# A change to a kernel

A Trainium2 kernel in raw Bass. Each change is traced through the code before it is run; then its result is given, and at the end why.

## The inputs

The reference program's inputs, by name, type and shape:

~~~text
x: float32 [8, 128, 256]
ctx_2048: float32 [8, 128, 256]
mask_BxS2_bk0: bool [8, 128]
g_xattn: float32 [4]
g_ffn: float32 [4]
L0_xattn_Wq: float32 [256, 256]
L0_xattn_Wk: float32 [256, 256]
L0_xattn_Wv: float32 [256, 256]
L0_ffn_w_gate: float32 [1024, 256]
L0_ffn_w_up: float32 [1024, 256]
L0_ffn_w_down: float32 [256, 1024]
L1_xattn_ln_w: float32 [256]
L1_xattn_ln_b: float32 [256]
L1_xattn_wq: float32 [2048, 256]
L1_xattn_wq_scale: float32 []
L1_xattn_q_in_scale: float32 [256]
L1_xattn_wqx: float32 [2048, 256]
L1_xattn_wqx_scale: float32 []
L1_xattn_qx_in_scale: float32 [256]
L1_xattn_wk: float32 [1024, 256]
L1_xattn_wk_scale: float32 []
L1_xattn_k_in_scale: float32 [256]
L1_xattn_wv: float32 [1024, 256]
L1_xattn_wv_scale: float32 []
L1_xattn_v_in_scale: float32 [256]
L1_xattn_w_kv_x: float32 [2048, 256]
L1_xattn_qln_w: float32 [128]
L1_xattn_qln_b: float32 [128]
L1_xattn_kln_w: float32 [128]
L1_xattn_kln_b: float32 [128]
L1_xattn_qxln_w: float32 [128]
L1_xattn_qxln_b: float32 [128]
L1_xattn_kxln_w: float32 [128]
L1_xattn_kxln_b: float32 [128]
L1_xattn_wproj: float32 [256, 4096]
L1_xattn_proj_w_scale: float32 []
L1_xattn_proj_in_scale: float32 []
L1_xattn_proj_smooth: float32 [4096]
L1_ffn_ln1_w: float32 [256]
L1_ffn_ln2_w: float32 [256]
L1_ffn_Wq: float32 [256, 256]
L1_ffn_Wk: float32 [256, 256]
L1_ffn_Wv: float32 [256, 256]
L1_ffn_Wo: float32 [256, 256]
L1_ffn_A: float32 [256, 16]
L1_ffn_B: float32 [16, 1024]
L1_ffn_W_in_base: float32 [1024, 256]
L1_ffn_W_up_base: float32 [1024, 256]
L1_ffn_W_down: float32 [256, 1024]
L2_xattn_Wq: float32 [256, 256]
L2_xattn_bq: float32 [256]
L2_xattn_Wkv: float32 [256, 512]
L2_xattn_bkv: float32 [512]
L2_xattn_Wp: float32 [256, 256]
L2_xattn_bp: float32 [256]
L2_ffn_gate_w: float32 [256, 8]
L2_ffn_w1: float32 [8, 256, 128]
L2_ffn_b1: float32 [8, 128]
L2_ffn_w2: float32 [8, 128, 256]
L2_ffn_b2: float32 [8, 256]
L2_ffn_shared_w1: float32 [256, 256]
L2_ffn_shared_b1: float32 [256]
L2_ffn_shared_w2: float32 [256, 256]
L2_ffn_shared_b2: float32 [256]
L3_ffn_SU_ug: float32 [256]
L3_ffn_SU_dp: float32 [1024]
L3_ffn_Wscale_ug: float32 [2048]
L3_ffn_Wscale_dp: float32 [256]
L3_ffn_W_up: float32 [1024, 256]
L3_ffn_W_gate: float32 [1024, 256]
L3_ffn_W_down: float32 [256, 1024]
~~~

## The kernel

This version passes the check below. Parts that the changes do not touch are left out, as marked.

~~~python
from contextlib import ExitStack
import concourse.bass as bass
from concourse import mybir
ALU = mybir.AluOpType
ACT = mybir.ActivationFunctionType
AX = mybir.AxisListType
F32 = mybir.dt.float32
BF16 = mybir.dt.bfloat16
U8 = mybir.dt.uint8
U16 = mybir.dt.uint16
P = 128
NB = 8
D = 256
KC = D // P
G = 2
STEPS = NB // G
FF = 1024
FC = FF // P
MAGIC = 1.5 * 2.0 ** 23
NEG = -1.0e30
class Flag:
    def __init__(self, sem, per=1):
        self.sem, self.per, self.base = sem, per, 0
    def at(self, i, g, k=0):
        return self.nth(i, G * k + g)
    def nth(self, i, n):
        return i * (G * self.per) + (self.base + n + 1)
class StepFlag(Flag):
    def at(self, i, k=0):
        return i * self.per + (self.base + k + 1)
class Chain:
    def __init__(self, eng, sem):
        self.eng, self.sem, self.n = eng, sem, 0
    def link(self, ins):
        ins.then_inc(self.sem, 1)
        self.n += 1
        self.eng.wait_ge(self.sem, self.n)
# ... lines 38 to 48 left out
def program(nc, t, out, layers=8):
    with ExitStack() as ctx:
        def sb(name, shape, dt=F32):
            return ctx.enter_context(nc.sbuf_tensor(name, shape, dt))
        def sem(name):
            return ctx.enter_context(nc.semaphore(name))
        def flag(name, per=1):
            return Flag(sem(name), per)
        def step_flag(name, per=1):
            return StepFlag(sem(name), per)
        X = sb("X", [P, NB, D])
# ... lines 60 to 64 left out
        small = sb("small", [P, G, 96])
        eps5 = sb("eps5", [P, 1])
        minus_half = sb("minus_half", [P, 96])
        ident = sb("ident", [P, P])
# ... lines 69 to 74 left out
        ctxT = sb("ctxT", [P, G, KC, P])
        PS = ctx.enter_context(nc.psum_tensor("PS", [P, NB, 512], F32))
        def bank(g, n):
            return PS[:, 4 * g + n, :]
# ... lines 79 to 83 left out
        def view(tile, at, *shape, dt=F32):
            n = 1
            for s in shape:
                n *= s
            words = n * (2 if dt in (BF16, U16) else 4) // 4
            v = tile[:, at:at + words]
            if dt != F32:
                v = v.bitcast(dt)
            names = ["a", "b", "c", "d", "e"][:len(shape)]
            if len(shape) > 1:
                v = v.rearrange(f"p ({' '.join(names)}) -> p {' '.join(names)}", **dict(zip(names, shape)))
            return v, at + words
# ... lines 96 to 104 left out
        ctx_read = [sem(f"ctx_read{g}") for g in range(G)]
        ctx_base = [0]
        def ctx_loaded(eng, i, g):
            eng.wait_ge(ctx_in[g], i * 16 + 16 * (ctx_base[0] + 1))
# ... lines 109 to 113 left out
        x_done = flag("x_done")
# ... lines 115 to 118 left out
        def norm_vector(dve, ch, i, again=None):
# ... lines 120 to 123 left out
            for g in range(G):
                b = i * G + g
                dve.wait_ge(rstd_ready.sem, rstd_ready.at(i, g))
                normed = nc.vector.tensor_scalar(xn[:, g, :], X[:, b, :], moments[:, g, 0:1], rstd[:, g, :],
# ... lines 128 to 131 left out
                else:
                    normed.then_inc(xn_ready.sem, 1)
        def norm_gpsimd(pool, ch, i):
            for g in range(G):
                pool.wait_ge(stats_ready.sem, stats_ready.at(i, g))
                ch.link(nc.gpsimd.tensor_tensor(rstd[:, g, :], moments[:, g, 1:2], eps5[:], ALU.add))
                nc.gpsimd.tensor_tensor(rstd[:, g, :], rstd[:, g, :], minus_half[:, 0:1],
                                        ALU.pow).then_inc(rstd_ready.sem, 1)
# ... lines 140 to 145 left out
        def norm_scalar(act, i):
            for g in range(G):
                act.wait_ge(xnT_done.sem, xnT_done.at(i, g))
                nc.scalar.copy(xT[:, :, g, :], bank(g, 0)[:, 0:D].rearrange("p (k t) -> p k t", k=KC)).then_inc(xT_ready.sem, 1)
        def rsqrt_vector(ch, x, n):
            y, z = root[:, 0, 0:n], root[:, 1, 0:n]
            i32 = mybir.dt.int32
            ch.link(nc.vector.tensor_single_scalar(y.bitcast(i32), x.bitcast(i32), 1, ALU.arith_shift_right))
            ch.link(nc.vector.tensor_scalar(y.bitcast(i32), y.bitcast(i32), -1.0, float(0x5F3759DF), ALU.mult, ALU.add))
            for step in range(3):
                ch.link(nc.vector.scalar_tensor_tensor(z, y, -0.5, y, ALU.mult, ALU.mult))
                ch.link(nc.vector.tensor_tensor(z, z, x, ALU.mult))
                ch.link(nc.vector.scalar_tensor_tensor(y, z, 1.5, y, ALU.add, ALU.mult))
            return y
# ... lines 160 to 170 left out
        HA, DA = 32, 8
        TA = HA // 4
        wA_q, n_ = view(early, 0, KC, D)
        wA_kv, n_ = view(early, n_, KC, 2 * D)
# ... lines 175 to 199 left out
        def ctx_sync(sp, i):
            for g in range(G):
                sp.wait_ge(ctx_read[g], i + (ctx_base[0] + 1))
                sp.dma_start(ctxT[:, g], t["ctxT"][:, :, i * G + g, :]).then_inc(ctx_in[g], 16)
        def A_tensor(pe, i):
            norm_tensor(pe, i)
            for g in range(G):
# ... lines 207 to 211 left out
                last.then_inc(ctx_read[g], 1)
# ... lines 213 to 224 left out
            def weigh(r):
                g, half = divmod(r, 2)
                for j in range(4):
                    pe.wait_ge(A_exp.sem, A_exp.nth(i, 4 * r + j))
                    for m in range(4):
                        h = 4 * half + m + TA * j
                        last = nc.tensor.matmul(bank(1, g)[:, (DA + 1) * h:(DA + 1) * (h + 1)], A_[r % 2]["p"][:, j, m, :],
                                                A_[g]["v1"][:, h, :], start=True, stop=True)
                last.then_inc(A_pv.sem, 1)
            for r in range(4):
                g, half = divmod(r, 2)
# ... lines 236 to 238 left out
                for j in range(4):
                    if r:
                        pe.wait_ge(A_exp.sem, A_exp.nth(i, 4 * r - 4 + j))
# ... lines 242 to 244 left out
                        last = nc.tensor.matmul(bank(0, j)[:, m * P:(m + 1) * P], A_[g]["kT"][rows, tt, :],
                                                A_[g]["qT"][rows, tt, :], start=True, stop=True)
# ... lines 247 to 250 left out
        def A_scalar(act, ch, i):
            norm_scalar(act, i)
            for g in range(G):
                act.wait_ge(A_qkv.sem, A_qkv.at(i, g))
                nc.scalar.activation(A_[g]["sq"][:, 0, :], bank(g, 1)[:, 0:D], ACT.Square)
                nc.scalar.activation(A_[g]["sq"][:, 1, :], bank(g, 2)[:, 0:D], ACT.Square).then_inc(A_sq.sem, 1)
            for n, name in enumerate(("qT", "kT")):
                for g in range(G):
                    act.wait_ge(A_turned.sem, A_turned.at(i, g, 2 * n))
                    nc.scalar.copy(A_[g][name][:, 0:4, :].rearrange("p a b -> p (a b)"), bank(g, 2 * n)).then_inc(A_turned_act.sem, 1)
            for r in range(4):
                if r >= 2:
                    act.wait_ge(A_pv.sem, A_pv.nth(i, r - 2))
                for j in range(4):
                    act.wait_ge(A_scores.sem, A_scores.nth(i, 4 * r + j))
                    nc.scalar.activation(A_[r % 2]["p"][:, j].rearrange("p a b -> p (a b)"), bank(0, j), ACT.Exp,
                                         scale=DA ** -0.5).then_inc(A_exp.sem, 1)
        def A_gpsimd(pool, ch, i):
            norm_gpsimd(pool, ch, i)
        def A_vector(dve, ch, i):
# ... lines 271 to 275 left out
                ch.link(nc.vector.tensor_reduce(small[:, g, 0:2 * HA], A_[g]["sq"].rearrange("p a (h d) -> p (a h) d", d=DA), AX.X, ALU.add))
# ... lines 277 to 288 left out
            for g in range(G):
                b = i * G + g
                dve.wait_ge(A_pv.sem, A_pv.nth(i, 2 * g + 1))
# ... lines 292 to 298 left out
        def add_to_x(dve, ch, b, res, scale):
            nc.vector.scalar_tensor_tensor(X[:, b, :], res, scale, X[:, b, :], ALU.mult, ALU.add).then_inc(x_done.sem, 1)
        SUB.append((ctx_sync, A_tensor, A_scalar, A_gpsimd, A_vector))
        WPROJ = 16384
        n_ = WPROJ
# ... lines 304 to 309 left out
        n_ = 1536
# ... lines 311 to 362 left out
        def B_tensor(pe, i):
# ... lines 364 to 375 left out
            for g in range(G):
                pe.wait_ge(B_qT.sem, B_qT.at(i, g))
                for w, at in ((0, 2), (1, 0)):
                    for n in range(2):
                        for k in range(KC):
                            last = nc.tensor.matmul(bank(g, at + n), B_[g]["qT"][:, k, :], qB[w][:, k, n * 512:(n + 1) * 512],
                                                    start=k == 0, stop=k == KC - 1)
                last.then_inc(B_gateup.sem, 1)
            for g in range(G):
                pe.wait_ge(B_h.sem, B_h.at(i, g))
                for a in range(FC):
                    last = nc.tensor.transpose(banks(g, 2)[:, a * P:(a + 1) * P], B_[g]["h2"][:, a * P:(a + 1) * P], ident[:])
# ... lines 388 to 404 left out
        def B_scalar(act, ch, i):
            norm_scalar(act, i)
            for g in range(G):
                act.wait_ge(B_qturned.sem, B_qturned.at(i, g))
                nc.scalar.copy(B_[g]["qT"].rearrange("p a b -> p (a b)"), bank(g, 0)[:, 0:P].bitcast(BF16)).then_inc(B_qT.sem, 1)
            for g in range(G):
                act.wait_ge(B_gateup.sem, B_gateup.at(i, g))
                nc.scalar.activation(B_[g]["silu"], banks(g, 2), ACT.Silu, scale=small[:, g, 4:5]).then_inc(B_silu.sem, 1)
            for g in range(G):
                act.wait_ge(B_hturned.sem, B_hturned.at(i, g))
                nc.scalar.copy(B_[g]["hT"].rearrange("p a b -> p (a b)"), banks(g, 2)).then_inc(B_hT.sem, 1)
            for g in range(G):
                act.wait_ge(B_hqturned.sem, B_hqturned.at(i, g))
                nc.scalar.copy(B_[g]["hqT"].rearrange("p a b -> p (a b)"), bank(g, 2).bitcast(BF16)).then_inc(B_hqT.sem, 1)
        def B_gpsimd(pool, ch, i):
            norm_gpsimd(pool, ch, i)
        def quantize(ch, g, src, scaled, whole, norm, done, at, scales):
            s = small[:, g, at:at + 1]
            r = small[:, g, at + 1:at + 2]
            ch.link(nc.vector.tensor_reduce(s, src, AX.X, ALU.max, apply_absolute_value=True))
            ch.link(nc.vector.tensor_scalar(s, s, norm, 1e-5, ALU.mult, ALU.max))
            ch.link(nc.vector.reciprocal(r, s))
            ch.link(nc.vector.tensor_scalar(r, r, 127.0 * norm, None, ALU.mult))
            ch.link(nc.vector.tensor_scalar(scaled, src, r, MAGIC, ALU.mult, ALU.add))
            scales()
            nc.vector.tensor_scalar(whole, scaled, MAGIC, 127.0, ALU.subtract, ALU.min).then_inc(done, 1)
        def B_vector(dve, ch, i):
# ... lines 432 to 439 left out
            for g in range(G):
# ... lines 441 to 443 left out
                for s in (4, 2, 1):
                    a = h.rearrange("p (o two s) -> p o two s", two=2, s=s * P)
                    b = h2.rearrange("p (o two s) -> p o two s", two=2, s=s * P)
                    add = nc.vector.tensor_tensor(b[:, :, 0, :], a[:, :, 0, :], a[:, :, 1, :], ALU.add)
# ... lines 448 to 457 left out
                    ch.link(nc.vector.tensor_scalar(small[:, g, 11:12], small[:, g, 10:11], gates[:, 1, 0:1], None, ALU.mult))
                quantize(ch, g, banks(g, 0), B_[g]["h"], B_[g]["hq"], 1.0 / 32, B_hq.sem, 8, scales)
            for g in range(G):
                dve.wait_ge(B_down.sem, B_down.at(i, g))
                add_to_x(dve, ch, i * G + g, bank(g, 3)[:, 0:D], small[:, g, 11:12])
        SUB.append((None, B_tensor, B_scalar, B_gpsimd, B_vector))
        HC, KVH, DC = 16, 8, 128
        ROUNDS = 8
        wC, n_ = {}, 0
        for name, a, w in (("q", KC, 2048), ("qx", KC, 2048), ("k", KC, 1024), ("v", KC, 1024), ("kvx", KC, 2048), ("proj", 32, D)):
            wC[name], n_ = view(late, n_, a, w)
            if name != "proj":
                LOADS[2].append((wC[name], "C_" + name))
        col = sb("C_col", [P, 52])
# ... lines 472 to 491 stand in the diff
        C_rstd2 = flag("C_rstd2")
# ... lines 493 to 501 stand in the diff
        C_p = flag("C_p", ROUNDS)
        C_pturned = flag("C_pturned", ROUNDS)
        C_pT = flag("C_pT", ROUNDS)
        C_o = flag("C_o", ROUNDS)
        C_cat = flag("C_cat", ROUNDS)
# ... lines 507 to 516 stand in the diff
            at = 0
            for name in ("q", "qx", "k", "kvx"):
                w = wC[name] if name != "kvx" else wC[name][:, :, 0:1024]
                heads = w.shape[2] // DC
                for k in range(KC):
                    v = w[:, k, :].rearrange("p (h d) -> p h d", d=DC)
                    c = centre[:, at:at + heads]
                    ch.link(nc.vector.tensor_reduce(c, v, AX.X, ALU.add))
                    ch.link(nc.vector.tensor_scalar(c, c, 1.0 / DC, None, ALU.mult))
                    ch.mark(nc.vector.tensor_tensor(v, v, c.unsqueeze(2).broadcast_to([P, heads, DC]), ALU.subtract))
                    at += heads
            nc.vector.memset(root[:, 0, :], 1.0).then_inc(C_prepared, 1)
        BEFORE[2, 4] = C_before_vector
        BEFORE[2, 1] = lambda pe, ch: pe.wait_ge(C_prepared, 1)
        def to_fp8(ch, y, m, t, out):
            ch.link(nc.vector.tensor_single_scalar(m.bitcast(U16), y.bitcast(U16), 0x7F80, ALU.bitwise_and))
            ch.link(nc.vector.tensor_scalar(m, m, 2.0 ** -6, 1.5 * 2.0 ** 20, ALU.max, ALU.mult))
            ch.link(nc.vector.tensor_tensor(t, y, m, ALU.add))
            return nc.vector.tensor_tensor(out, t, m, ALU.subtract)
        def C_vector(dve, ch, i):
# ... lines 537 to 543 left out
                                        ALU.subtract, ALU.mult).then_inc(xn_ready.sem, 1)
            for g in range(G):
                c = C_[g]
                dve.wait_ge(xT_ready.sem, xT_ready.at(i, g))
                for n in range(4):
                    for k in range(KC):
                        at = n * KC + k
                        last = nc.vector.tensor_scalar(c["t_in"][:, at * P:(at + 1) * P], xT[:, k, g, :], inv[:, at:at + 1], 448.0,
                                                       ALU.mult, ALU.min)
                ch.link(last)
                ch.link(nc.vector.tensor_scalar(c["y_in"], c["t_in"], -448.0, None, ALU.max))
                ch.link(to_fp8(ch, c["y_in"], c["m_in"], c["t_in"], c["t_in"]))
                for n in range(4):
                    for k in range(KC):
# ... lines 558 to 613 stand in the diff
                for k in range(KC):
# ... lines 615 to 716 stand in the diff
        wD = {}
        for name, a, w in (("q", KC, 512), ("k", KC, 512), ("v", KC, D), ("o", KC, D), ("a", KC, 16)):
            wD[name], n_ = view(early, n_, a, w)
            LOADS["3 attention"].append((wD[name], "D_" + name))
        wD["b"], n_ = view(early, n_, FF)
        LOADS["3 attention"].append((wD["b"][0:16, :], "D_b"))
        n_ = 0
        for name, a, w in (("in", KC, FF), ("up", KC, FF), ("down", FC, D)):
            wD[name], n_ = view(late, n_, a, w)
            LOADS[3].append((wD[name], "D_" + name))
        LATE_4 = n_
        D_col = sb("D_col", [P, 4])
        D_mask = sb("D_mask", [P, P])
        D_mask4 = sb("D_mask4", [P, 4, P], BF16)
# ... lines 731 to 733 left out
        D_ = [{} for _ in range(G)]
        for g in range(G):
            w, n_ = work[:, g, :], 0
            D_[g]["p"], n_ = view(w, n_, 16, P)
            D_[g]["pT"], n_ = view(w, n_, 16, P)
# ... lines 739 to 742 left out
        n_ = 5888
        D_oT = sb("D_oT", [P, KC, G, P])
        D_aoT, _ = view(work[:, 0, :], 0, KC, G * P)
        D_mod, _ = view(work[:, 0, :], 512, D)
        D_prod, _ = view(work[:, 0, :], 768, D)
        D_silu, _ = view(work[:, 1, :], 0, FC, D)
        D_m, _ = view(work[:, 1, :], 2048, FC, D)
# ... lines 750 to 782 left out
        def D_vector(dve, ch, i):
            def again(g):
                nc.vector.tensor_tensor_reduce(D_[g]["xb"], xn[:, g, :], xn[:, g, :], 1.0 / D, 0.0, ALU.mult, ALU.add,
# ... lines 786 to 790 left out
            for g in range(G):
                dve.wait_ge(D_scores.sem, D_scores.at(i, g))
                mx = small[:, g, 0:16]
                s = PS[:, 4 * g:4 * g + 4, :].rearrange("p j (t k) -> p (j t) k", t=4)
                ch.link(nc.vector.tensor_reduce(mx, s, AX.X, ALU.max))
                nc.vector.tensor_scalar(mx, mx, -DD ** -0.5, None, ALU.mult).then_inc(D_max.sem, 1)
            for g in range(G):
                dve.wait_ge(D_pturned.sem, D_pturned.at(i, g))
                s = PS[:, 4 * g:4 * g + 4, :].rearrange("p j x -> p (j x)")
                nc.vector.tensor_copy(D_[g]["pT"].rearrange("p a b -> p (a b)"), s).then_inc(D_pT.sem, 1)
            for g in range(G):
                dve.wait_ge(D_pv.sem, D_pv.at(i, g))
                ch.link(nc.vector.reciprocal(small[:, g, 32:48], small[:, g, 16:32]))
# ... lines 804 to 812 left out
            nc.vector.tensor_tensor(D_m.rearrange("p a b -> p (a b)"), D_silu.rearrange("p a b -> p (a b)"),
                                    PS[:, 4:8, :].rearrange("p j x -> p (j x)"), ALU.mult).then_inc(D_ms_ready.sem, 1)
# ... lines 815 to 818 left out
        def D_gpsimd(pool, ch, i):
            norm_gpsimd(pool, ch, i)
            for g in range(G):
                pool.wait_ge(D_ms.sem, D_ms.at(i, g))
                ch.link(nc.gpsimd.tensor_tensor(rstd[:, g, :], moments[:, g, 1:2], eps6[:], ALU.add))
                nc.gpsimd.tensor_tensor(rstd[:, g, :], rstd[:, g, :], minus_half[:, 0:1], ALU.pow).then_inc(D_rstd2.sem, 1)
        def D_scalar(act, ch, i):
            for g in range(G):
                act.wait_ge(xnT_done.sem, xnT_done.at(i, g))
                for m, dst in enumerate((xT, x2T)):
                    for k in range(KC):
                        last = nc.scalar.activation(dst[:, k, g, :], bank(g, 0)[:, k * P:(k + 1) * P], ACT.Copy,
                                                    scale=D_col[:, 2 * m + k:2 * m + k + 1])
                last.then_inc(xT_ready.sem, 1)
            for g in range(G):
                act.wait_ge(D_qkv.sem, D_qkv.at(i, g))
                nc.scalar.copy(D_[g]["v"], bank(g, 3)[:, 0:D])
                nc.scalar.copy(D_[g]["qk"].rearrange("p a b -> p (a b)"), banks(g, 1)).then_inc(D_qkvs.sem, 1)
            for g in range(G):
                act.wait_ge(D_max.sem, D_max.at(i, g))
                for n in range(16):
                    last = nc.scalar.activation(D_[g]["p"][:, n, :], bank(g, n // 4)[:, (n % 4) * P:(n % 4 + 1) * P], ACT.Exp,
                                                scale=DD ** -0.5, bias=small[:, g, n:n + 1], accum_out=small[:, g, 16 + n:17 + n])
                last.then_inc(D_exp.sem, 1)
            for g in range(G):
                act.wait_ge(D_oturned.sem, D_oturned.at(i, g))
                nc.scalar.copy(D_oT[:, :, g, :], bank(g, 1)[:, 0:D].rearrange("p (k t) -> p k t", k=KC)).then_inc(D_oTs.sem, 1)
            act.wait_ge(D_ao.sem, D_ao.at(i))
            nc.scalar.copy(D_aoT.rearrange("p a b -> p (a b)"), bank(0, 2)).then_inc(D_aos.sem, 1)
# ... lines 848 to 850 left out
            nc.scalar.activation(D_silu.rearrange("p a b -> p (a b)"), PS[:, 0:4, :].rearrange("p j x -> p (j x)"), ACT.Silu).then_inc(D_silus.sem, 1)
# ... lines 852 to 885 left out
                    last = nc.tensor.matmul(bank(g, 0)[:, h * DD:(h + 1) * DD], D_[g]["pT"][:, n, :], D_[g]["v"][:, h * DD:(h + 1) * DD],
                                            start=True, stop=True)
# ... lines 888 to 924 left out
        HE, DE, TE = 16, 16, 8
        ROWS = 64
        n_ = LATE_4
# ... lines 928 to 931 left out
        E_bias, n_ = view(late, n_, 4 * D)
        LOADS[4].append((E_bias, "E_bias"))
        LATE_5 = n_
        E_kT, _ = view(early, 0, TE, NB * P, dt=BF16)
        E_vs = sb("E_vs", [P, 2, D])
        E_v, _ = view(work[:, 0, :], 4096, NB, D)
        E_vq, _ = view(work[:, 1, :], 5120, NB, D, dt=BF16)
# ... lines 939 to 979 left out
        def E_before_tensor(pe, ch):
            pe.wait_ge(x_done.sem, 4 * NB)
            with pe.Fori(0, STEPS) as i:
# ... lines 983 to 987 left out
                for g in range(G):
                    pe.wait_ge(E_kstack.sem, E_kstack.at(i, g))
                    for tt in range(TE):
                        last = nc.tensor.transpose(bank(g, 1).bitcast(BF16)[:, tt * P:(tt + 1) * P],
                                                   E_[g]["stack"][:, 2 * tt:2 * tt + 2].rearrange("p a b c -> p (a b c)"), ident_b[:])
                        if tt == 0:
                            last.then_inc(ctx_read[g], 1)
# ... lines 995 to 1007 left out
        def E_before_vector(dve, ch):
# ... lines 1009 to 1032 left out
            nc.vector.tensor_reduce(vm, E_v.rearrange("p b d -> p d b"), AX.X, ALU.max, apply_absolute_value=True).then_inc(E_vmax, 1)
# ... lines 1034 to 1037 left out
            nc.vector.tensor_scalar(E_vq, E_v, MAGIC, MAGIC, ALU.add, ALU.subtract).then_inc(E_prepared, 1)
# ... lines 1039 to 1042 left out
        def E_tensor(pe, i):
# ... lines 1044 to 1055 left out
            def scores(u):
                h, g = divmod(u, G)
                if h == 0:
                    pe.wait_ge(E_qTs.sem, E_qTs.at(i, g))
                else:
                    pe.wait_ge(E_exp.sem, E_exp.nth(i, u - G))
                r = slice(ROWS * (h % 2), ROWS * (h % 2) + ROWS)
                for n in range(2):
                    last = nc.tensor.matmul(bank(g, 2 + n), E_[g]["qT"][r, h // 2, :], E_kT[r, h // 2, n * 512:(n + 1) * 512],
                                            start=True, stop=True)
                last.then_inc(E_scores.sem, 1)
            def turn(u):
                g = u % G
                pe.wait_ge(E_pb.sem, E_pb.nth(i, u))
                if u >= G:
                    pe.wait_ge(E_pT.sem, E_pT.nth(i, u - G))
# ... lines 1072 to 1074 left out
            def weigh(u):
                h, g = divmod(u, G)
                pe.wait_ge(E_pT.sem, E_pT.nth(i, u))
                for b in range(NB):
                    last = nc.tensor.matmul(bank(g, 0)[:, h * DE:(h + 1) * DE], E_[g]["pT"][:, b, :], E_vq[:, b, h * DE:(h + 1) * DE],
                                            start=b == 0, stop=b == NB - 1)
                last.then_inc(E_pv.sem, 1)
# ... lines 1082 to 1101 left out
        def E_scalar(act, ch, i):
            norm_scalar(act, i)
            for g in range(G):
                act.wait_ge(E_qturned.sem, E_qturned.at(i, g))
                nc.scalar.copy(E_[g]["qT"].rearrange("p a b -> p (a b)"), bank(g, 0).bitcast(BF16)).then_inc(E_qTs.sem, 1)
            def turn(u):
                g = u % G
                act.wait_ge(E_pturned.sem, E_pturned.nth(i, u))
                if u >= G:
                    act.wait_ge(E_pv.sem, E_pv.nth(i, u - G))
                nc.scalar.copy(E_[g]["pT"].rearrange("p a b -> p (a b)"), bank(g, 1).bitcast(BF16)).then_inc(E_pT.sem, 1)
            for u in range(HE * G):
                h, g = divmod(u, G)
                act.wait_ge(E_max.sem, E_max.nth(i, u))
                if u >= G:
                    act.wait_ge(E_pb.sem, E_pb.nth(i, u - G))
                nc.scalar.activation(E_[g]["e"], banks(g, 2), ACT.Exp, scale=small[:, g, h:h + 1],
                                     bias=small[:, g, 48 + h:49 + h], accum_out=small[:, g, 64 + h:65 + h]).then_inc(E_exp.sem, 1)
# ... lines 1120 to 1122 left out
            for g in range(G):
                act.wait_ge(E_oturned.sem, E_oturned.at(i, g))
                nc.scalar.copy(E_[g]["oT"].rearrange("p a b -> p (a b)"), bank(g, 1)[:, 0:D]).then_inc(E_oTs.sem, 1)
        def E_vector(dve, ch, i):
# ... lines 1127 to 1139 left out
            def maximum(h, g):
                dve.wait_ge(E_scores.sem, E_scores.at(i, g, h))
                ch.link(nc.vector.tensor_reduce(small[:, g, 80:81], banks(g, 2), AX.X, ALU.max))
                nc.vector.tensor_scalar(small[:, g, 48 + h:49 + h], small[:, g, 80:81], small[:, g, 32 + h:33 + h],
                                        5.541263545158426, ALU.mult, ALU.add).then_inc(E_max.sem, 1)
            for u in range(G):
                maximum(0, u)
            for u in range(HE * G):
                h, g = divmod(u, G)
                dve.wait_ge(E_exp.sem, E_exp.nth(i, u))
                if u >= G:
                    dve.wait_ge(E_pturned.sem, E_pturned.nth(i, u - G))
                nc.vector.tensor_scalar(E_[g]["pb"], E_[g]["e"], MAGIC, MAGIC, ALU.add, ALU.subtract).then_inc(E_pb.sem, 1)
# ... lines 1153 to 1166 left out
        n_ = LATE_5
# ... lines 1168 to 1177 left out
        F_h, _ = view(work[:, 0, :], 0, 10, D)
# ... lines 1179 to 1242 left out
        def F_scalar(act, ch, i):
# ... lines 1244 to 1247 left out
            for n in range(5):
                act.wait_ge(F_hidden.sem, F_hidden.at(i, n))
                for m in range(2):
                    last = nc.scalar.activation(F_h[:, 2 * n + m, :], HIDDEN[n % 4][:, m * D:(m + 1) * D], ACT.Gelu,
                                                bias=F_col[:, 2 * n + m:2 * n + m + 1])
# ... lines 1253 to 1297 left out
        G_on, n_ = view(work[:, 0, :], 4096, NB, P)
        G_off, n_ = view(work[:, 0, :], n_, NB, P)
        LOADS[6].append((G_mask8[:], "G_mask"))
        G_valid = sb("G_valid", [P, NB])
        G_ = [{} for _ in range(G)]
# ... lines 1303 to 1316 left out
        def G_before_vector(dve, ch):
            flat = lambda v: v.rearrange("p a b -> p (a b)")
# ... lines 1319 to 1328 left out
        def G_vector(dve, ch, i):
            norm_vector(dve, ch, i)
            for g in range(G):
                b = i * G + g
                dve.wait_ge(G_scores.sem, G_scores.at(i, g))
                s, mx = G_[g]["s"], small[:, g, 0:1]
# ... lines 1335 to 1354 left out
                nc.scalar.copy(G_[g]["pT"], bank(g, 1)[:, 0:P]).then_inc(G_pT.sem, 1)
# ... lines 1356 to 1369 left out
                nc.tensor.matmul(bank(g, 2)[:, 0:D], G_[g]["pT"], G_[g]["v"], start=True, stop=True).then_inc(G_o.sem, 1)
        SUB.append((G_sync, G_tensor, G_scalar, B_gpsimd, G_vector))
        n_ = LATE_7
# ... lines 1373 to 1376 left out
        H_row, n_ = view(late, n_, D)
# ... lines 1378 to 1383 left out
        H_rT, _ = view(work[:, 0, :], 0, KC, D)
        H_silu, _ = view(work[:, 0, :], 512, FC, D)
        H_h, _ = view(work[:, 0, :], 2560, FC, D)
        H_h2, _ = view(work[:, 1, :], 0, FC, D)
        H_yT, _ = view(work[:, 1, :], 2048, FC, D)
# ... lines 1389 to 1478 left out
        def _(sp):
# ... lines 1480 to 1533 left out
        def _(pool):
# ... lines 1535 to 1546 left out
        def _(act):
# ... lines 1548 to 1551 left out
        def _(pe):
# ... lines 1553 to 1558 left out
        def _(dve):
# ... lines 1560 to 1642 left out
~~~

## The check

Each version is built for the chip and then run in the instruction-level simulator with its race detector on. The run must end, and the outputs must be finite and agree with the reference within bounds. A version can fail by a data race, a semaphore race, a deadlock, NaN or inf, wrong values, a read of memory that it has not written, or a refusal by the build. The simulator fills memory that was never written with NaN and refuses most reads of bytes that still belong to an earlier tile. The race detector takes semaphore waits and drains, with what follows from them, as order. Queue order serves between TensorE's matmuls and transposes, except in the row-tile case below; on another engine it does not order a compute instruction's write after an earlier compute instruction's read, whatever the distance. It also counts as data races, when nothing orders them, two engines on one PSUM bank and 32-partition quadrant, reads included; two matmuls from different row tiles of one tiling mode into one bank and quadrant; and two Pool instructions in which different Q7 cores both read or both write the same 16 partitions, the cores being counted from each operand's start partition. A wait on an engine's compute instruction covers its earlier compute instructions. Most reads of SBUF or PSUM bytes last written under another tensor's name are refused, padding included.

## Change 1, to the kernel above

~~~diff
--- before.py
+++ after.py
@@ -472,20 +472,21 @@
         c_ln_w, c_ln_b, c_in, c_head, c_smooth = col[:, 0:2], col[:, 2:4], col[:, 4:12], col[:, 12:20], col[:, 20:52]
         inv = sb("C_inv", [P, 40])
         scalar = sb("C_scalar", [P, 6])
-        square = sb("C_square", [P, 3])
+        square = sb("C_square", [P, 2, 8])
         out_scale = sb("C_out_scale", [P, 1])
         LOADS[2] += [(col[:], "C_col"), (scalar[:], "C_scalar")]
         centre = sb("C_centre", [P, 96])
         C_ = [{} for _ in range(G)]
         for g in range(G):
             w, n_ = work[:, g, :], 0
-            for name in ("kn", "qn", "kT", "qT", "v", "cat", "p", "pT"):
+            for name in ("kn", "qn", "kT", "qT", "cat", "p", "pT"):
                 C_[g][name], n_ = view(w, n_, 4, P)
             C_[g]["t"], n_ = view(w, n_, 4, P)
             C_[g]["y"], n_ = view(w, n_, 4, P, dt=BF16)
             C_[g]["m"], n_ = view(w, n_, 4, P, dt=BF16)
-            C_[g]["xs"], n_ = view(w, n_, 4, KC, P)
-            C_[g]["t_in"], _ = view(w, 6 * 512, 8 * P)
+            C_[g]["v"], n_ = view(w, n_, 2, 4, P)
+            C_[g]["xs"] = sb(f"C_xs{g}", [P, 4, KC, P])
+            C_[g]["t_in"], _ = view(w, 5 * 512, 8 * P)
             C_[g]["y_in"], _ = view(w, 0, 8 * P, dt=BF16)
             C_[g]["m_in"], _ = view(w, 512, 8 * P, dt=BF16)
         C_stats2 = flag("C_stats2")
@@ -493,9 +494,13 @@
         C_xs = flag("C_xs")
         C_kvq = flag("C_kvq", ROUNDS)
         C_sq = flag("C_sq", ROUNDS)
+        C_v = flag("C_v", ROUNDS // 2)
+        C_sd = flag("C_sd", ROUNDS)
         C_kqn = flag("C_kqn", ROUNDS)
-        C_kqturned = flag("C_kqturned", ROUNDS)
-        C_kqT = flag("C_kqT", ROUNDS)
+        C_kturned = flag("C_kturned", ROUNDS // 2)
+        C_kT = flag("C_kT", ROUNDS // 2)
+        C_qturned = flag("C_qturned", ROUNDS)
+        C_qT = flag("C_qT", ROUNDS)
         C_scores = flag("C_scores", ROUNDS)
         C_max = flag("C_max", ROUNDS)
         C_exp = flag("C_exp", ROUNDS)
@@ -507,10 +512,24 @@
         C_out = flag("C_out")
         WEIGHT_USERS.update({(2, 4), (2, 2)})
         C_prepared = sem("C_prepared")
+        KBANK, VBANK, QBANK, TBANK, SBANK, PBANK, OBANK, OUTBANK = range(NB)
+        heads4 = lambda n: PS[:, n, :].rearrange("p (h d) -> p h d", h=4)
+        over_head = lambda v: v.unsqueeze(2).broadcast_to([P, 4, P])
+        flat = lambda v: v.rearrange("p a b -> p (a b)")
+        def in_turn(stages):
+            units = [(g, r) for r in range(ROUNDS) for g in range(G)]
+            for n in range(len(units) + max(lag for lag, _ in stages)):
+                for lag, stage in stages:
+                    if 0 <= n - lag < len(units):
+                        stage(*units[n - lag])
         def C_before_vector(dve, ch):
             ch.mark(nc.vector.reciprocal(inv[:, 0:8], c_in))
             ch.mark(nc.vector.reciprocal(inv[:, 8:40], c_smooth))
-            ch.link(nc.vector.tensor_tensor(square[:], scalar[:, 0:3], scalar[:, 0:3], ALU.mult))
+            ch.link(nc.vector.memset(square[:].rearrange("p a b -> p (a b)"), 1.0))
+            for cross, at, n in ((0, 0, 0), (1, 0, 1), (0, 4, 2)):
+                sq, w_ln, scale = square[:, cross, at:at + 4], c_head[:, 4 * cross + at // 2:4 * cross + at // 2 + 1], scalar[:, n:n + 1]
+                ch.link(nc.vector.tensor_scalar(sq, sq, scale, scale, ALU.mult, ALU.mult))
+                ch.link(nc.vector.tensor_tensor(w_ln, w_ln, scale, ALU.mult))
             ch.link(nc.vector.tensor_scalar(square[:], square[:], 1.0 / DC, None, ALU.mult))
             ch.link(nc.vector.tensor_tensor(out_scale[:], scalar[:, 4:5], scalar[:, 5:6], ALU.mult))
             ch.link(nc.vector.tensor_tensor(out_scale[:], out_scale[:], gates[:, 0, 1:2], ALU.mult))
@@ -558,56 +577,46 @@
                         at = n * KC + k
                         last = nc.vector.tensor_scalar(c["xs"][:, n, k, :], c["t_in"][:, at * P:(at + 1) * P], c_in[:, at:at + 1], None, ALU.mult)
                 last.then_inc(C_xs.sem, 1)
-            for r in range(ROUNDS):
-                cross, half = r // 4, r % 2
-                for g in range(G):
-                    c = C_[g]
-                    dve.wait_ge(C_sq.sem, C_sq.at(i, g, r))
-                    ss = small[:, g, 0:8]
-                    if half == 0:
-                        nc.vector.tensor_reduce(ss[:, 4:8], c["kn"], AX.X, ALU.add)
-                    ch.link(nc.vector.tensor_reduce(ss[:, 0:4], c["qn"], AX.X, ALU.add))
-                    n = 8 if half == 0 else 4
-                    ch.link(nc.vector.tensor_scalar(ss[:, 0:4], ss[:, 0:4], square[:, cross:cross + 1], 1e-5, ALU.mult, ALU.add))
-                    if half == 0:
-                        ch.link(nc.vector.tensor_scalar(ss[:, 4:8], ss[:, 4:8], square[:, 2:3] if not cross else 1.0 / DC, 1e-5,
-                                                        ALU.mult, ALU.add))
-                    rs = rsqrt_vector(ch, ss[:, 0:n], n)
-                    ch.link(nc.vector.tensor_scalar(rs[:, 0:4], rs[:, 0:4], scalar[:, cross:cross + 1], None, ALU.mult))
-                    if half == 0 and not cross:
-                        ch.link(nc.vector.tensor_scalar(rs[:, 4:8], rs[:, 4:8], scalar[:, 2:3], None, ALU.mult))
-                    if half == 0:
-                        nc.vector.tensor_tensor(c["kn"], bank(g, 0).rearrange("p (h d) -> p h d", h=4),
-                                                rs[:, 4:8].unsqueeze(2).broadcast_to([P, 4, P]), ALU.mult)
-                    nc.vector.tensor_tensor(c["qn"], bank(g, 2).rearrange("p (h d) -> p h d", h=4),
-                                            rs[:, 0:4].unsqueeze(2).broadcast_to([P, 4, P]), ALU.mult).then_inc(C_kqn.sem, 1)
-                for g in range(G):
-                    dve.wait_ge(C_scores.sem, C_scores.at(i, g, r))
-                    mx = small[:, g, 8:12]
-                    ch.link(nc.vector.tensor_reduce(mx, bank(g, 2).rearrange("p (h d) -> p h d", h=4), AX.X, ALU.max))
-                    nc.vector.tensor_scalar(mx, mx, -DC ** -0.5, None, ALU.mult).then_inc(C_max.sem, 1)
-                for g in range(G):
-                    c = C_[g]
-                    dve.wait_ge(C_exp.sem, C_exp.at(i, g, r))
-                    ch.link(nc.vector.reciprocal(small[:, g, 16:20], small[:, g, 12:16]))
-                    nc.vector.tensor_tensor(c["p"], c["p"], small[:, g, 16:20].unsqueeze(2).broadcast_to([P, 4, P]),
-                                            ALU.mult).then_inc(C_p.sem, 1)
-                for g in range(G):
-                    c = C_[g]
-                    dve.wait_ge(C_o.sem, C_o.at(i, g, r))
-                    smooth = inv[:, 8 + 4 * r:12 + 4 * r].unsqueeze(2).broadcast_to([P, 4, P])
-                    ch.link(nc.vector.tensor_tensor(c["t"], bank(g, 1).rearrange("p (h d) -> p h d", h=4), smooth, ALU.mult))
-                    ch.link(nc.vector.tensor_scalar(c["y"], c["t"], 448.0, -448.0, ALU.min, ALU.max))
-                    to_fp8(ch, c["y"], c["m"], c["t"], c["cat"]).then_inc(C_cat.sem, 1)
+            def normed(g, r):
+                c, rs = C_[g], small[:, g, 0:8]
+                dve.wait_ge(C_sd.sem, C_sd.at(i, g, r))
+                if r % 2 == 0:
+                    nc.vector.tensor_tensor(c["kn"], heads4(KBANK), over_head(rs[:, 4:8]), ALU.mult)
+                nc.vector.tensor_tensor(c["qn"], heads4(QBANK), over_head(rs[:, 0:4]), ALU.mult).then_inc(C_kqn.sem, 1)
+            def largest(g, r):
+                mx = small[:, g, 8:12]
+                dve.wait_ge(C_scores.sem, C_scores.at(i, g, r))
+                ch.link(nc.vector.tensor_reduce(mx, heads4(SBANK), AX.X, ALU.max))
+                nc.vector.tensor_scalar(mx, mx, -DC ** -0.5, None, ALU.mult).then_inc(C_max.sem, 1)
+            def probabilities(g, r):
+                c = C_[g]
+                dve.wait_ge(C_exp.sem, C_exp.at(i, g, r))
+                ch.link(nc.vector.reciprocal(small[:, g, 16:20], small[:, g, 12:16]))
+                nc.vector.tensor_tensor(c["p"], c["p"], over_head(small[:, g, 16:20]), ALU.mult).then_inc(C_p.sem, 1)
+            def rounded(g, r):
+                c = C_[g]
+                dve.wait_ge(C_o.sem, C_o.at(i, g, r))
+                ch.link(nc.vector.tensor_tensor(c["t"], heads4(OBANK), over_head(inv[:, 8 + 4 * r:12 + 4 * r]), ALU.mult))
+                ch.link(nc.vector.tensor_scalar(c["y"], c["t"], 448.0, -448.0, ALU.min, ALU.max))
+                to_fp8(ch, c["y"], c["m"], c["t"], c["cat"]).then_inc(C_cat.sem, 1)
+            in_turn([(2, largest), (2, probabilities), (0, normed), (3, rounded)])
             for g in range(G):
                 dve.wait_ge(C_out.sem, C_out.at(i, g))
-                add_to_x(dve, ch, i * G + g, bank(g, 3)[:, 0:D], out_scale[:])
+                add_to_x(dve, ch, i * G + g, PS[:, OUTBANK, g * D:(g + 1) * D], out_scale[:])
         def C_gpsimd(pool, ch, i):
             norm_gpsimd(pool, ch, i)
             for g in range(G):
                 pool.wait_ge(C_stats2.sem, C_stats2.at(i, g))
                 ch.link(nc.gpsimd.tensor_tensor(rstd[:, g, :], moments[:, g, 1:2], eps5[:], ALU.add))
                 nc.gpsimd.tensor_tensor(rstd[:, g, :], rstd[:, g, :], minus_half[:, 0:1], ALU.pow).then_inc(C_rstd2.sem, 1)
+            def deviations(g, r):
+                n = 8 if r % 2 == 0 else 4
+                rs = small[:, g, 0:n]
+                pool.wait_ge(C_sq.sem, C_sq.at(i, g, r))
+                ch.link(nc.gpsimd.tensor_tensor(rs, rs, square[:, r // 4, 0:n], ALU.mult))
+                ch.link(nc.gpsimd.tensor_tensor(rs, rs, eps5[:, 0:1].broadcast_to([P, n]), ALU.add))
+                nc.gpsimd.tensor_tensor(rs, rs, minus_half[:, 0:n], ALU.pow).then_inc(C_sd.sem, 1)
+            in_turn([(0, deviations)])
         def C_scalar(act, ch, i):
             for g in range(G):
                 act.wait_ge(xnT_done.sem, xnT_done.at(i, g))
@@ -615,102 +624,118 @@
                     last = nc.scalar.activation(xT[:, k, g, :], bank(g, 0)[:, k * P:(k + 1) * P], ACT.Identity,
                                                 scale=c_ln_w[:, k:k + 1], bias=c_ln_b[:, k:k + 1])
                 last.then_inc(xT_ready.sem, 1)
-            for r in range(ROUNDS):
-                cross, half = r // 4, r % 2
-                flat = lambda v: v.rearrange("p a b -> p (a b)")
-                for g in range(G):
-                    c = C_[g]
-                    act.wait_ge(C_kvq.sem, C_kvq.at(i, g, r))
-                    if half == 0:
-                        nc.scalar.activation(flat(c["kn"]), bank(g, 0), ACT.Square)
-                        nc.scalar.activation(flat(c["v"]), bank(g, 1), ACT.Copy, scale=scalar[:, 3:4] if not cross else 1.0)
-                    nc.scalar.activation(flat(c["qn"]), bank(g, 2), ACT.Square).then_inc(C_sq.sem, 1)
-                for g in range(G):
-                    c = C_[g]
-                    act.wait_ge(C_kqturned.sem, C_kqturned.at(i, g, r))
-                    h = 4 * cross
-                    if half == 0:
-                        nc.scalar.activation(flat(c["kT"]), bank(g, 0), ACT.Identity, scale=c_head[:, h + 2:h + 3], bias=c_head[:, h + 3:h + 4])
-                    nc.scalar.activation(flat(c["qT"]), bank(g, 1), ACT.Identity, scale=c_head[:, h:h + 1],
-                                         bias=c_head[:, h + 1:h + 2]).then_inc(C_kqT.sem, 1)
-                for g in range(G):
-                    c = C_[g]
-                    act.wait_ge(C_max.sem, C_max.at(i, g, r))
+            def squares(g, r):
+                c, cross, half = C_[g], r // 4, r % 2
+                act.wait_ge(C_kvq.sem, C_kvq.at(i, g, r))
+                if half == 0:
                     for h in range(4):
-                        last = nc.scalar.activation(c["p"][:, h, :], bank(g, 2)[:, h * P:(h + 1) * P], ACT.Exp, scale=DC ** -0.5,
-                                                    bias=small[:, g, 8 + h:9 + h], accum_out=small[:, g, 12 + h:13 + h])
-                    last.then_inc(C_exp.sem, 1)
-                for g in range(G):
-                    c = C_[g]
-                    act.wait_ge(C_pturned.sem, C_pturned.at(i, g, r))
-                    nc.scalar.copy(flat(c["pT"]), bank(g, 0)).then_inc(C_pT.sem, 1)
+                        nc.scalar.activation(c["kn"][:, h, :], PS[:, KBANK, h * P:(h + 1) * P], ACT.Square,
+                                             accum_out=small[:, g, 4 + h:5 + h])
+                for h in range(4):
+                    last = nc.scalar.activation(c["qn"][:, h, :], PS[:, QBANK, h * P:(h + 1) * P], ACT.Square,
+                                                accum_out=small[:, g, h:h + 1])
+                last.then_inc(C_sq.sem, 1)
+                if half == 0:
+                    nc.scalar.activation(flat(c["v"][:, (r // 2) % 2]), PS[:, VBANK, :], ACT.Copy,
+                                         scale=scalar[:, 3:4] if not cross else 1.0).then_inc(C_v.sem, 1)
+            def k_and_q(g, r):
+                c, h = C_[g], 4 * (r // 4)
+                if r % 2 == 0:
+                    act.wait_ge(C_kturned.sem, C_kturned.at(i, g, r // 2))
+                    nc.scalar.activation(flat(c["kT"]), PS[:, TBANK, :], ACT.Identity, scale=c_head[:, h + 2:h + 3],
+                                         bias=c_head[:, h + 3:h + 4]).then_inc(C_kT.sem, 1)
+                act.wait_ge(C_qturned.sem, C_qturned.at(i, g, r))
+                nc.scalar.activation(flat(c["qT"]), PS[:, TBANK, :], ACT.Identity, scale=c_head[:, h:h + 1],
+                                     bias=c_head[:, h + 1:h + 2]).then_inc(C_qT.sem, 1)
+            def exps(g, r):
+                c = C_[g]
+                act.wait_ge(C_max.sem, C_max.at(i, g, r))
+                for h in range(4):
+                    last = nc.scalar.activation(c["p"][:, h, :], PS[:, SBANK, h * P:(h + 1) * P], ACT.Exp, scale=DC ** -0.5,
+                                                bias=small[:, g, 8 + h:9 + h], accum_out=small[:, g, 12 + h:13 + h])
+                last.then_inc(C_exp.sem, 1)
+            def p_T(g, r):
+                act.wait_ge(C_pturned.sem, C_pturned.at(i, g, r))
+                nc.scalar.copy(flat(C_[g]["pT"]), PS[:, PBANK, :]).then_inc(C_pT.sem, 1)
+            in_turn([(2, exps), (0, squares), (1, k_and_q), (2, p_T)])
         def C_tensor(pe, i):
             norm_tensor(pe, i)
             def project(dst, src, w, c0):
                 for k in range(KC):
                     last = nc.tensor.matmul(dst, src(k), w[:, k, c0:c0 + 512], start=k == 0, stop=k == KC - 1)
                 return last
-            for r in range(ROUNDS):
+            def projections(g, r):
+                c = C_[g]
                 cross, quad, half = r // 4, (r // 2) % 2, r % 2
-                for g in range(G):
-                    c = C_[g]
-                    if r == 0:
-                        pe.wait_ge(C_xs.sem, C_xs.at(i, g))
-                    if r == 4:
-                        ctx_loaded(pe, i, g)
-                    x_of = lambda n: (lambda k: c["xs"][:, n, k, :])
-                    ctx_of = lambda k: ctxT[:, g, k, :]
-                    if half == 0:
-                        if r:
-                            pe.wait_ge(C_cat.sem, C_cat.at(i, g, r - 1))
-                        if not cross:
-                            project(bank(g, 0), x_of(2), wC["k"], 512 * quad)
-                            project(bank(g, 1), x_of(3), wC["v"], 512 * quad)
-                        else:
-                            project(bank(g, 0), ctx_of, wC["kvx"], 512 * quad)
-                            last = project(bank(g, 1), ctx_of, wC["kvx"], 1024 + 512 * quad)
-                            if quad:
-                                last.then_inc(ctx_read[g], 1)
-                    project(bank(g, 2), x_of(cross), wC["qx" if cross else "q"], 1024 * quad + 512 * half).then_inc(C_kvq.sem, 1)
-                for g in range(G):
-                    c = C_[g]
-                    pe.wait_ge(C_kqn.sem, C_kqn.at(i, g, r))
-                    if half == 0:
-                        for h in range(4):
-                            nc.tensor.transpose(bank(g, 0)[:, h * P:(h + 1) * P], c["kn"][:, h, :], ident[:])
-                    if half:
-                        pe.wait_ge(C_cat.sem, C_cat.at(i, g, r - 1))
+                x_of = lambda n: (lambda k: c["xs"][:, n, k, :])
+                ctx_of = lambda k: ctxT[:, g, k, :]
+                if r == 0:
+                    pe.wait_ge(C_xs.sem, C_xs.at(i, g))
+                if r == 4:
+                    ctx_loaded(pe, i, g)
+                if 2 * r + g:
+                    pe.wait_ge(C_kqn.sem, C_kqn.nth(i, 2 * r + g - 1))
+                    pe.wait_ge(C_v.sem, C_v.nth(i, G * ((r + 1) // 2) - 1 if half or g == 0 else 2 * (r // 2)))
+                if half == 0:
+                    if not cross:
+                        project(PS[:, KBANK, :], x_of(2), wC["k"], 512 * quad)
+                        project(PS[:, VBANK, :], x_of(3), wC["v"], 512 * quad)
+                    else:
+                        project(PS[:, KBANK, :], ctx_of, wC["kvx"], 512 * quad)
+                        last = project(PS[:, VBANK, :], ctx_of, wC["kvx"], 1024 + 512 * quad)
+                        if quad:
+                            last.then_inc(ctx_read[g], 1)
+                project(PS[:, QBANK, :], x_of(cross), wC["qx" if cross else "q"], 1024 * quad + 512 * half).then_inc(C_kvq.sem, 1)
+            def turn_k(g, r):
+                pe.wait_ge(C_kqn.sem, C_kqn.at(i, g, r))
+                if r % 2 == 0:
+                    if 2 * r + g:
+                        pe.wait_ge(C_qT.sem, C_qT.nth(i, 2 * r + g - 1))
                     for h in range(4):
-                        last = nc.tensor.transpose(bank(g, 1)[:, h * P:(h + 1) * P], c["qn"][:, h, :], ident[:])
-                    last.then_inc(C_kqturned.sem, 1)
-                for g in range(G):
-                    c = C_[g]
-                    pe.wait_ge(C_kqT.sem, C_kqT.at(i, g, r))
-                    for h in range(4):
-                        last = nc.tensor.matmul(bank(g, 2)[:, h * P:(h + 1) * P], c["qT"][:, h, :], c["kT"][:, 2 * half + h // 2, :],
-                                                start=True, stop=True)
-                    last.then_inc(C_scores.sem, 1)
-                for g in range(G):
-                    c = C_[g]
-                    pe.wait_ge(C_p.sem, C_p.at(i, g, r))
-                    for h in range(4):
-                        last = nc.tensor.transpose(bank(g, 0)[:, h * P:(h + 1) * P], c["p"][:, h, :], ident[:])
-                    last.then_inc(C_pturned.sem, 1)
-                for g in range(G):
-                    c = C_[g]
-                    pe.wait_ge(C_pT.sem, C_pT.at(i, g, r))
-                    for h in range(2):
-                        last = nc.tensor.matmul(bank(g, 1)[:, h * D:(h + 1) * D], c["v"][:, 2 * half + h, :],
-                                                c["pT"][:, 2 * h:2 * h + 2, :].rearrange("p a b -> p (a b)"), start=True, stop=True)
-                    last.then_inc(C_o.sem, 1)
-                for g in range(G):
-                    c = C_[g]
-                    pe.wait_ge(C_cat.sem, C_cat.at(i, g, r))
-                    for h in range(4):
-                        last = nc.tensor.matmul(bank(g, 3)[:, 0:D], c["cat"][:, h, :], wC["proj"][:, 4 * r + h, :],
-                                                start=r == 0 and h == 0, stop=r == ROUNDS - 1 and h == 3)
-                    if r == ROUNDS - 1:
-                        last.then_inc(C_out.sem, 1)
+                        last = nc.tensor.transpose(PS[:, TBANK, h * P:(h + 1) * P], C_[g]["kn"][:, h, :], ident[:])
+                    last.then_inc(C_kturned.sem, 1)
+            def turn_q(g, r):
+                if r % 2 == 0:
+                    pe.wait_ge(C_kT.sem, C_kT.at(i, g, r // 2))
+                else:
+                    pe.wait_ge(C_qT.sem, C_qT.nth(i, 2 * r + g - 1))
+                for h in range(4):
+                    last = nc.tensor.transpose(PS[:, TBANK, h * P:(h + 1) * P], C_[g]["qn"][:, h, :], ident[:])
+                last.then_inc(C_qturned.sem, 1)
+            def scores(g, r):
+                c = C_[g]
+                pe.wait_ge(C_qT.sem, C_qT.at(i, g, r))
+                if 2 * r + g:
+                    pe.wait_ge(C_exp.sem, C_exp.nth(i, 2 * r + g - 1))
+                for h in range(4):
+                    last = nc.tensor.matmul(PS[:, SBANK, h * P:(h + 1) * P], c["qT"][:, h, :], c["kT"][:, 2 * (r % 2) + h // 2, :],
+                                            start=True, stop=True)
+                last.then_inc(C_scores.sem, 1)
+            def turn_p(g, r):
+                pe.wait_ge(C_p.sem, C_p.at(i, g, r))
+                if 2 * r + g:
+                    pe.wait_ge(C_pT.sem, C_pT.nth(i, 2 * r + g - 1))
+                for h in range(4):
+                    last = nc.tensor.transpose(PS[:, PBANK, h * P:(h + 1) * P], C_[g]["p"][:, h, :], ident[:])
+                last.then_inc(C_pturned.sem, 1)
+            def weigh(g, r):
+                c = C_[g]
+                pe.wait_ge(C_pT.sem, C_pT.at(i, g, r))
+                pe.wait_ge(C_v.sem, C_v.at(i, g, r // 2))
+                if 2 * r + g:
+                    pe.wait_ge(C_cat.sem, C_cat.nth(i, 2 * r + g - 1))
+                for h in range(2):
+                    last = nc.tensor.matmul(PS[:, OBANK, h * D:(h + 1) * D], c["v"][:, (r // 2) % 2, 2 * (r % 2) + h, :],
+                                            c["pT"][:, 2 * h:2 * h + 2, :].rearrange("p a b -> p (a b)"), start=True, stop=True)
+                last.then_inc(C_o.sem, 1)
+            def out(g, r):
+                pe.wait_ge(C_cat.sem, C_cat.at(i, g, r))
+                for h in range(4):
+                    last = nc.tensor.matmul(PS[:, OUTBANK, g * D:(g + 1) * D], C_[g]["cat"][:, h, :], wC["proj"][:, 4 * r + h, :],
+                                            start=r == 0 and h == 0 and g == 0, stop=r == ROUNDS - 1 and h == 3)
+                if r == ROUNDS - 1:
+                    last.then_inc(C_out.sem, 1)
+            in_turn([(2, scores), (0, projections), (1, turn_k), (3, weigh), (1, turn_q), (2, turn_p), (4, out)])
         SUB.append((ctx_sync, C_tensor, C_scalar, C_gpsimd, C_vector))
         HD_, DD = 16, 16
         n_ = 0
~~~

### Trace

1. Hunks, in order.
- Setup hunk: `square` becomes [P,2,8]. In `work`, `v` moves behind `m` and becomes two slots. `xs` leaves `work` for new tensors `C_xs0/1`. `t_in` moves to word 2560.
- Flags: `C_v`, `C_sd`, `C_kturned`, `C_kT`, `C_qturned`, `C_qT` replace `C_kqturned` and `C_kqT`.
- Banks: eight named banks are shared by both g (K=0, V=1, Q=2, T=3, S=4, P=5, O=6, OUT=7). `in_turn` staggers 16 units u=2r+g.
- `C_before_vector`: q and k scales fold into `square` and `c_head`.
- DVE, Pool, ACT and PE bodies are rewritten as stages. The rsqrt moves to Pool as `deviations`. `add_to_x` reads half g of bank 7.

2. Layout of `work` per g, in words: kn 0, qn 512, kT 1024, qT 1536, cat 2048, p 2560, pT 3072, t 3584, y 4096, m 4352, v 4608 to 5632. `t_in` is 2560 to 3584, over p and pT. `y_in` and `m_in` lie over kn and qn. The old layout ended at 6144, so it fits. `C_xs0/1` add 8 KiB per partition; the SBUF total cannot be formed from the printed lines. Both are written by DVE before `C_xs` is incremented, and PE waits on that at r==0.

3. Prepared constants. `square` is filled with 1.0, then q self, q cross and k self are multiplied by scale twice; all are divided by DC. k cross stays 1/DC, as before. `c_head` indices are 0, 4 and 2, matching `c_head[:, h]` and `c_head[:, h+2]`. The scale of rs now sits in the weight, the same product. Each op is linked. Pool's operands are all SBUF: `square[:, r//4, 0:n]`, a broadcast of `eps5`, `minus_half[:, 0:n]`. No legality problem shows.

4. Does the stagger deadlock? At a middle trip n=6, PE runs scores(4), needing qT(4) from ACT trip 5 and exp(3) from ACT trip 5. Then projections(6) needs kqn(5) from DVE trip 5. turn_k(5) needs qT(4). weigh(3) needs pT(3), ACT trip 5, and cat(2), DVE trip 5. turn_q(5) needs the K copy or qT(4); for an even round, kT comes from ACT trip n after exps(n-2) and squares(n), both fed by PE work already issued. turn_p(4) needs DVE's probabilities(4), which needs exps(4). out(2) needs cat(2). Every wait points backwards, so it advances.

5. `C_v` values. `nth(i, ...)` for u=1 gives n=0, the V copy of (0,0). (0,1) and (1,1) give 1. (0,2) gives 2*1-1=1, and (1,2) gives 2. Each names the last reader of bank 1. Bank 0 and bank 2 are released by `C_kqn` of u-1, behind which stand the ACT squares through `C_sq` and `C_sd`.

6. Banks 3 to 6. T: turn_k waits qT(u-1), turn_q waits kT(u) or qT(u-1). S: scores waits exp(u-1), after the DVE maximum. P: turn_p waits pT(u-1). O: weigh waits cat(u-1). All reads precede those increments.

7. SBUF reuse. squares(u) overwrites kn and qn after `C_kvq`(u); projections(u) is issued after turn_q(u-2), and a wait on an engine's compute instruction covers its earlier compute instructions. kT and qT: turn_k(u), PE trip u+1, follows scores(u-2), trip u. p: scores(u) follows turn_p(u-2). pT: turn_p(u), trip u+2, follows weigh(u-2), trip u+1. cat: weigh(u), trip u+3, follows out(u-2), trip u+2. `small` 0:8 is released by kqn(u-1), 8:12 by exp(u-1). 16:20 is rewritten on DVE after a linked reduction that covers the earlier read. Two v slots are far apart from their readers.

8. Bank 7's accumulation bits. `start` is true only at r=0, h=0, g=0. The Trainium skill's PSUM page says such a matmul clears the bits of the whole bank and quadrants, and a later group in disjoint columns overwrites where the bit is clear. out(0,0) precedes out(1,0) on PE, so g=1's columns 256:512 start by overwriting and then add. Values hold.

9. Bank 7's end: is PE finished with it when DVE reads? The reader is `dve.wait_ge(C_out.sem, C_out.at(i, g))`, then `add_to_x(..., PS[:, OUTBANK, g * D:(g + 1) * D], ...)`. For i=0, g=0 the value is base+1. It is met by out(0,7), unit 14, at PE trip 18. out(1,7), unit 15, is issued at trip 19, after `pe.wait_ge(C_cat.sem, C_cat.at(i, g, r))` for unit 15. It writes four matmuls into `PS[:, OUTBANK, 256:512]`.

10. What DVE does meanwhile. Its last staged call is rounded(1,7), incrementing `C_cat` for unit 15. That releases PE's out(1,7). DVE then waits only for C_out ≥ base+1, already given or soon given by unit 14, and reads bank 7 columns 0:256 on all partitions. The remaining order to look for is out(1,7) before add_to_x(g=0): it would need base+2, which is waited only in the g=1 trip. The reverse order, PE behind the DVE read, does not exist either, since `x_done` is not waited in out. So a TensorE write and a VectorE read on bank 7, all four quadrants, are unordered. The columns are disjoint, but the check counts by bank and quadrant, and the PSUM page reports a collision for disjoint columns too. Before the change, `bank(g, 3)` kept them in banks 3 and 7.

11. Across steps: out(0,0) of i+1 waits a `C_cat` that DVE gives after both add_to_x of step i, so that edge is closed. `norm_tensor` writing banks 0 and 4 is left out in part; xn of i+1 follows add_to_x on DVE.

12. Weighing. Steps 2 to 8 leave values, deadlock and semaphores sound. The unordered pair in step 10 recurs in every step of C, and both sides are released at about the same time by `C_cat` of unit 15. The forecast is a data race on PSUM bank 7, between out(1,7) and add_to_x of g=0. A shortage of SBUF space from the 8 KiB is a lesser possibility that cannot be excluded.

Verdict before the run: it fails with a data race (chance of passing: 4 in 100).

### Result

The version failed with a data race.

~~~text
PsumBankConflict: PSUM bank conflict (core 0): PE WRITE(PS) and the earlier DVE READ(PS) both use PSUM bank 7, partitions 0-31, and nothing orders them: the earlier instruction is DVE instruction #703 and engine PE is only synchronized with DVE instructions through #702.
Prior Instruction I-4863 : DVE TensorScalarPtr wait:S[C_out]>=R[DVE_tmp_4380] out=[dt.float32@X_set:R[DVE_tmp_4375][[2048, 128], [1, 256]]] in=[dt.float32@PS_set+3584:[[4096, 128], [1, 256]], dt.float32@C_out_scale_set:[[1, 128], [1, 1]], dt.float32@X_set:R[DVE_tmp_4375][[2048, 128], [1, 256]]] op0=AluOpType.mult reverse0=False op1=AluOpType.add reverse1=False apply_transpose=False is_tensor_scalar_addr=False is_scalar_tensor_tensor=True is_tensor_tensor_scan=False negate_second_output=False  update:S[x_done]++1
Current Instruction I-2652 :  PE Matmult wait:S[C_cat]>=R[PE_tmp_2595] out=[dt.float32@PS_set+3840:[[4096, 128], [1, 256]]] in=[dt.float32@late_set+23552:[[24576, 128], [1, 256]], dt.float32@work_set+8192:[[12288, 128], [1, 128]]] start_tensor_calc=False stop_tensor_calc=False tile_size=(128, 128) tile_position=(0, 0) 
~~~

## Trying a fix

Steps 9 and 10 of the trace found it. DVE #703, I-4863, reads `PS_set+3584`, bank 7 columns 0:256, after `C_out.at(i, g)` for g=0; PE's I-2652 writes `PS_set+3840`, columns 256:512, after `C_cat`. DVE must wait for both groups' count, `C_out.at(i, G - 1)`, before either read.

~~~diff
--- before.py
+++ after.py
@@ -602,5 +602,5 @@
             in_turn([(2, largest), (2, probabilities), (0, normed), (3, rounded)])
             for g in range(G):
-                dve.wait_ge(C_out.sem, C_out.at(i, g))
+                dve.wait_ge(C_out.sem, C_out.at(i, G - 1))
                 add_to_x(dve, ch, i * G + g, PS[:, OUTBANK, g * D:(g + 1) * D], out_scale[:])
         def C_gpsimd(pool, ch, i):
~~~

The count of base + 2 is given by `out(1,7)`, the last PE write of bank 7 in the step, so both reads follow every write. No deadlock arises: `out(1,7)` needs only `C_cat` of unit 15, which DVE gives in `rounded` before this wait. The next step's writes stand behind a later `C_cat`. The build already succeeded, so space is settled. What remains is a second fault hidden behind this one, perhaps in left-out lines; a pass is much the likelier. Chance of passing: 88 in 100.

The patched version stopped with an error in the simulator.

~~~text
RuntimeError: I-2652: start=False matmul into PS outside an open accumulation group in that PSUM bank (none started, already stopped, or the data belongs to another group): missing start=True?
~~~

### A second try, on top of the first

The first fault is gone and another one that it hid now shows. I-2652 is the matmul that the race named: h=0 of `out(1,7)`, writing `PS_set+3840`. Bank 7 has one accumulation group, opened by `start` at r=0, h=0, g=0, and the earlier rounds of g=1 joined it. But `stop=r == ROUNDS - 1 and h == 3` does not name g. So `out(0,7)`, unit 14, closes the group at h=3, and `out(1,7)`, unit 15, follows with `start=False` into a closed group: the message's "already stopped". The change shared the bank and limited `start` to g=0, but left `stop` per group. A repair can close the group once, at the last matmul into the bank, which is h=3 of `out(1,7)`. A new `start` for g=1 would instead clear the bits of g=0's columns.

~~~diff
--- before.py
+++ after.py
@@ -733,5 +733,5 @@
                 for h in range(4):
                     last = nc.tensor.matmul(PS[:, OUTBANK, g * D:(g + 1) * D], C_[g]["cat"][:, h, :], wC["proj"][:, 4 * r + h, :],
-                                            start=r == 0 and h == 0 and g == 0, stop=r == ROUNDS - 1 and h == 3)
+                                            start=r == 0 and h == 0 and g == 0, stop=r == ROUNDS - 1 and h == 3 and g == G - 1)
                 if r == ROUNDS - 1:
                     last.then_inc(C_out.sem, 1)
~~~

With `g == G - 1` the group stays open from `out(0,0)` through h=3 of `out(1,7)`, so no matmul of either half falls outside it, and DVE already waits for that last one before reading. The message and the earlier joins of g=1 point to a group kept per bank, so one stop should close both halves. The risk is that columns 0:256 still count as open when DVE reads them, or a further hidden fault in a later part; a pass is likelier. Chance of passing: 83 in 100.

The patched version passed the check.

The pass shows both edits together satisfying the simulator; the patched version was not run on a chip. The first cures the race, giving up only the overlap of the g=0 read with `out(1,7)`, which a shared bank does not allow. The second adds no order: it puts the simulator's end of the group at the last matmul. The open doubt about columns 0:256 at DVE's read is settled for the simulator.

## Why change 1 failed

The deciding rule is in the check and on the Trainium skill's PSUM page: two engines on one bank and quadrant must be ordered, whatever the columns. Before the change, `bank(g, 3)` put the groups in banks 3 and 7.

The second run adds the simulator's rule for matmuls written like these: one with `start=False` must fall within an accumulation group still open in its bank. Separate banks had given each group its own `start` and `stop`. On a chip `stop` is bookkeeping: the PSUM page finds no observable effect from `last_mm`, and the bits stay set until the next `first_mm` there. So the second edit only quiets the check; the first is the one that removes a fault a chip could meet.

The race can harm a chip: that page measured collisions between a TensorE write and a VectorE read at disjoint columns, with an error status and mostly wrong reads. This kernel was not run on a chip.

The trace in hindsight. The forecast was right about the race, and step 10 decided it. A second fault stood behind it: step 8 follows `start` through bank 7 but not `stop`, which the simulator also holds to the bank. Its account of the bits holds. Step 12 is false where it says "both sides are released at about the same time by `C_cat` of unit 15": that flag releases only the PE write, while the DVE read is released by `C_out` from unit 14, as steps 9 and 10 say. The work end at word 5632 and the `C_v` indices 0, 1, 1, 1, 2 hold when recomputed. The doubt about 8 KiB of SBUF space is settled: the patched version keeps `C_xs0` and `C_xs1` and builds. Step 11's remark on `norm_tensor` rested on left-out lines. The pass supports the waits of steps 4 to 7 in the simulator.

To carry over. When outputs of two groups move from separate PSUM banks into halves of one bank, check that each read of one half is ordered against every TensorE write to the other, by a wait on either side, since disjoint columns do not separate two engines. Where the matmuls of the two groups interleave, check too that `start` and, for the simulator, `stop` each fall once, at the first and the last matmul of the two groups together.
